# A change to a kernel

A Trainium2 kernel in raw Bass. Each change is traced through the code before it is run; then its result is given, and at the end why.

## The inputs

The reference program's inputs, by name, type and shape:

~~~text
x: float32 [128, 128, 512]
adj: float32 [128, 128, 128]
L0_gnn_Wq: float32 [512, 512]
L0_gnn_Wk: float32 [512, 512]
L0_gnn_Wv: float32 [512, 512]
L0_gnn_Wo: float32 [512, 512]
L1_gnn_router_w: float32 [512, 4]
L1_gnn_router_b: float32 [4]
L1_gnn_expert_w: float32 [4, 512, 512]
L1_gnn_bn_gamma: float32 [4, 512]
L1_gnn_bn_beta: float32 [4, 512]
~~~

## The kernel

This version passes the check below. Parts that the changes do not touch are left out, as marked.

~~~python
from contextlib import ExitStack
import concourse.bass as bass
from concourse import mybir
from concourse.alu_op_type import AluOpType as ALU
F32 = mybir.dt.float32
F32R = mybir.dt.float32r
I32 = mybir.dt.int32
ACT = mybir.ActivationFunctionType
AX = mybir.AxisListType
P = 128
HEADS = 16
EPS = 1e-5
def graph_block_program(nc, x, xT, adj, adjT, wqT, wkT, wvT, woT, router_w, router_b, expert_w,
                        gamma, beta, out):
    B, N, D = x.shape
    E = router_w.shape[2]
    C = D // P
    HPC = HEADS // C
    HD = D // HEADS
    HALF_SCALE = 0.5 * float(D) ** -0.5
    assert N == P and HD == 32 and B % 4 == 0 and B >= 20
    x1_dram = nc.dram_tensor("x1_scratch", (P, B, D), F32, kind="Internal").ap()
    expert_hi_dram = nc.dram_tensor("expert_hi_scratch", (E, P, C, D), F32, kind="Internal").ap()
    expert_lo_dram = nc.dram_tensor("expert_lo_scratch", (E, P, C, D), F32, kind="Internal").ap()
    conv_dram = nc.dram_tensor("conv_scratch", (P, B, D), F32, kind="Internal").ap()
    with ExitStack() as ctx:
        def sem(name):
            return ctx.enter_context(nc.semaphore(name))
        expert_of = ctx.enter_context(nc.sbuf_tensor("expert_of", [1, B], I32))
        square_sum = ctx.enter_context(nc.sbuf_tensor("square_sum", [P, E * D], F32))
        conv_sum = ctx.enter_context(nc.sbuf_tensor("conv_sum", [P, E * C], F32))
        ident = ctx.enter_context(nc.sbuf_tensor("ident", [P, P], F32))
        constants = ctx.enter_context(nc.sbuf_tensor("constants", [P, 2], F32))
        ones, minus_half = constants[:, 0:1], constants[:, 1:2]
        bank = [ctx.enter_context(nc.psum_tensor(f"bank{i}", [P, 512], F32)) for i in range(8)]
        ps_scores, ps_turned = bank[0:2], bank[2:4]
        ps_a, ps_b, ps_c, ps_small = bank[4:8]
        p1 = ExitStack()
        def sb(name, shape, dt=F32):
            return p1.enter_context(nc.sbuf_tensor(name, shape, dt))
# ... lines 41 to 72 left out
        stats, mean_var, var_eps, rstd = norm[:, 0:6], norm[:, 6:8], norm[:, 8:9], norm[:, 9:10]
# ... lines 74 to 100 left out
        turned = sem("turned")
# ... lines 102 to 129 left out
        stats_taken = sem("stats_taken")
        stats_joined = sem("stats_joined")
        var_ready = sem("var_ready")
# ... lines 133 to 145 left out
        SLOT_LOOP_START, SLOT_LOOP_END, SLOT_END = 8, B - 8, B + 6
        def run_slots(eng, slot, first):
            for t in range(first, SLOT_LOOP_START):
                slot(t // 4, t % 4, lambda b: 0 <= b < B)
            with eng.Fori(SLOT_LOOP_START // 4, SLOT_LOOP_END // 4, 1) as i:
                for u in range(4):
                    slot(i, u, lambda b: True)
            for t in range(SLOT_LOOP_END, SLOT_END):
                slot(t // 4, t % 4, lambda b: 0 <= b < B)
        def wait(eng, s, value):
            if not isinstance(value, int) or value > 0:
                eng.wait_ge(s, value)
        def half(i, u, k=0):
            return i * 2 + (u + k) // 2
        def quarter(i, u, k=0):
            return i + (u + k) // 4
        def pv_mod(u, k, m):
            return (u + k) % m
        Y = P + 2
        READY = 5 + E
# ... lines 166 to 169 left out
            def load_xT(pair):
                wait(sp, x_split, pair)
                sp.dma_start(xT_in[:, :, :], xT[:, bass.ds(pair, 1), :].rearrange(
                    "p g (c n) -> p (g c) n", c=C)).then_inc(ld_xT, 16)
# ... lines 174 to 245 left out
        def _(pool):
            pool.memset(ident[:, :], 0.0).then_inc(pool_zeroed, 1)
            pool.memset(conv_sum[:, :], 0.0).then_inc(pool_ready, 1)
            pool.memset(adjT_in[:, :, :, P + 1:P + 2], 1.0 / N).then_inc(pool_ready, 1)
            pool.memset(ones[:, :], 1.0).then_inc(pool_ready, 1)
            pool.memset(minus_half[:, :], -0.5).then_inc(pool_ready, 1)
            for e in range(E):
                pool.memset(rank[:, e:e + 1], float(E - e)).then_inc(pool_ready, 1)
            pool.wait_ge(pool_zeroed, 1)
            pool.affine_select(out=ident[:, :], in_=ident[:, :], compare_op=ALU.not_equal, fill=1.0,
                               base=0, pattern=[[-1, P]], channel_multiplier=1).then_inc(pool_ready, 1)
            pool.wait_ge(pool_ready, READY - 1)
            def split_xT(pair, par):
                wait(pool, ld_xT, 16 * (pair + 1))
                wait(pool, v_done, 2 * pair - 2)
                wait(pool, qk_done, C * (pair - 1))
                pool.sem_inc(pool_passed)
                pool.tensor_copy(xT_hi[:, par, :, :], xT_in[:, :, :]).then_inc(x_rounded, 1)
                wait(pool, x_rounded, pair + 1)
                pool.tensor_tensor(xT_lo[:, par, :, :], xT_in[:, :, :],
                                   xT_hi[:, par, :, :].bitcast(F32), ALU.subtract).then_inc(x_split, 1)
            def slot(i, u, live):
                t = i * 4 + u
                if u % 2 == 0:
                    pair = half(i, u) + 2
                    if live(2 * pair):
                        split_xT(pair, (u // 2) % 2)
                if live(t - 2):
                    wait(pool, var_ready, t - 1)
                    pool.tensor_tensor(rstd[:, :], var_eps[:, :], minus_half[:, 0:1],
                                       ALU.pow).then_inc(rstd_made, 1)
                b = t - 4
                if live(b):
                    wait(pool, expert_known, b + 1)
                    e = pool.value_load(expert_of[0:1, bass.ds(b, 1)], min_val=0, max_val=E - 1)
                    wait(pool, stats_added, b)
                    acc = conv_sum[:, bass.ds(e * C, C)]
                    pool.tensor_tensor(acc, acc, sums[:, :, 0], ALU.add).then_inc(stats_added, 1)
                b = t - 5
                if live(b):
                    if isinstance(b, int) and b == 0:
                        pool.wait_ge(squares_cleared, 1)
                    e = pool.value_load(expert_of[0:1, bass.ds(b, 1)], min_val=0, max_val=E - 1)
                    wait(pool, squared, b + 1)
                    wait(pool, squares_added, b)
                    acc = square_sum[:, bass.ds(e * D, D)]
                    pool.tensor_tensor(acc, acc, square[:, :], ALU.add).then_inc(squares_added, 1)
            run_slots(pool, slot, -4)
        @block.tensor
        def _(pe):
            def mm(dst, lhsT, rhs, start, stop):
                return pe.matmul(dst, lhsT, rhs, start=start, stop=stop)
            def mm3(dst, lhs, rhs):
                n = len(lhs)
                for i, ((lh, ll), (rh, rl)) in enumerate(zip(lhs, rhs)):
                    mm(dst, lh, rh, i == 0, False)
                    mm(dst, lh, rl, False, False)
                    last = mm(dst, ll, rh, False, i == n - 1)
                return last
            pe.wait_ge(pool_ready, READY)
            pe.wait_ge(w_split, 3)
            def slot(i, u, live):
# ... lines 308 to 310 left out
                def scores(c):
                    b = t
                    if not live(b):
                        return
                    if c == 0:
                        wait(pe, qk_split, b + 1)
                    wait(pe, biased, C * b + c - 1)
                    mm3(ps_scores[c % 2][:, :], [(q_hi[:, c, :], q_lo[:, c, :])],
                        [(k_hi[:, c, :, :].rearrange("p h m -> p (h m)"),
                          k_lo[:, c, :, :].rearrange("p h m -> p (h m)"))]).then_inc(scores_done, 1)
                def project_qk(c, dst):
                    nxt, npar = pair + 1, (par + 1) % 2
                    if not live(2 * nxt):
                        return
                    wait(pe, x_split, nxt + 1)
                    for i, k in enumerate("qk"):
                        last = mm3(dst[:, i * 2 * P:(i + 1) * 2 * P],
                                   [(w_hi[k][:, j, c * P:(c + 1) * P], w_lo[k][:, j, c * P:(c + 1) * P])
                                    for j in range(C)],
                                   [(xT_hi[:, npar, j, :], xT_lo[:, npar, j, :]) for j in range(C)])
                    last.then_inc(qk_done, 1)
                def turn(c):
                    b = t - 1
                    if not live(b):
                        return
                    if c == 0:
                        wait(pe, normalised, b + 1)
                    wait(pe, probT_copied, C * b + c - 1)
                    for h in range(HPC):
                        last = pe.transpose(ps_turned[c % 2][:, h * P:(h + 1) * P],
                                            prob[:, pv_mod(u, -1, 2), HPC * c + h, :], ident[:, :])
                    last.then_inc(turned, 1)
                def times_v(c):
                    b = t - 1
# ... lines 345 to 354 left out
                    if c == C - 1:
                        last.then_inc(pv_done, 1)
                scores(0)
                scores(1)
# ... lines 359 to 376 left out
                if live(b):
# ... lines 378 to 380 left out
                    for c in range(C):
                        last = mm(ps_small[0:1, P + 2:P + 2 + E], sums[:, c, 1:2],
                                  rw[:, c, :], c == 0, c == C - 1)
                    last.then_inc(router_done, 1)
                b = t + 2
                if live(b):
# ... lines 387 to 410 left out
                if live(b):
# ... lines 412 to 420 left out
                    for c in range(C):
                        last = mm(ps_a[:, :], yT_hi[:, y2, c, :], expert_lo[:, c, :], False, c == C - 1)
                    last.then_inc(conv_done, 1)
                b = t - 3
                if live(b):
# ... lines 426 to 433 left out
                    for c in range(C):
                        lhsT = x1[:, p4 % 2, c * P:(c + 1) * P]
                        dst = ps_c[:, c * Y:(c + 1) * Y] if c < C - 1 else ps_small[:, 0:Y]
                        last = mm(dst, lhsT, adjT_in[:, p4 // 2, p4 % 2, :], True, True)
                    last.then_inc(y_done, 1)
            run_slots(pe, slot, -2)
        @block.scalar
        def _(act):
            act.wait_ge(consts_set, HPC)
            def slot(i, u, live):
# ... lines 444 to 447 left out
                if live(b):
                    wait(act, y_done, b + 1)
                    wait(act, conv_done, b - 1)
                    act.activation(yT_hi[:, u % 2, 0:C - 1, :], ps_c[:, 0:(C - 1) * Y].rearrange(
                        "p (c n) -> p c n", c=C - 1)[:, :, 0:P], ACT.Copy)
                    act.activation(yT_hi[:, u % 2, C - 1, :], ps_small[:, 0:P], ACT.Copy).then_inc(y_rounded, 1)
                def copy_qk(c, src):
                    if live(2 * nxt):
                        wait(act, qk_done, C * nxt + c + 1)
                        wait(act, scores_done, 2 * C * (nxt - 1))
                        act.activation(qk[:, npar, c, :, :].rearrange("p k n -> p (k n)"), src[:, :],
                                       ACT.Copy).then_inc(qk_copied, 1)
                def copy_turned(c):
                    if live(t - 1):
                        wait(act, turned, C * (t - 1) + c + 1)
                        wait(act, pv_done, t - 1)
                        act.activation(probT[:, HPC * c:HPC * (c + 1), :].rearrange("p h n -> p (h n)"),
                                       ps_turned[c % 2][:, :], ACT.Copy).then_inc(probT_copied, 1)
                copy_qk((2 * u) % C, ps_a)
                copy_qk((2 * u) % C + 1, ps_b)
# ... lines 468 to 470 left out
                if live(b):
# ... lines 472 to 475 left out
                    for h in range(HPC):
                        last = act.activation(k_hi[:, :, h, :], qk[:, dpar, :, 1, side * P:side * P + P],
                                              ACT.Copy, scale=head_rows[:, h:h + 1])
                    last.then_inc(qk_rounded, 1)
                if live(t + 2):
                    wait(act, v_done, t + 3)
                    wait(act, pv_done, t - 1)
                    act.activation(v[:, pv_mod(u, 2, 4), :], ps_a[:, :], ACT.Copy).then_inc(v_copied, 1)
                copy_turned(2)
                copy_turned(3)
                def exps(h0, h1):
                    if live(t):
                        for h in range(h0, h1):
                            last = act.activation(prob[:, u % 2, h, :], prob[:, u % 2, h, :], ACT.Exp,
                                                  bias=neg_max2[:, u % 2, h:h + 1], scale=2.0,
                                                  accum_out=row_sum[:, u % 2, h:h + 1])
                        if h1 == HEADS:
                            last.then_inc(exp_done, 1)
                if live(t):
                    wait(act, abs_found, t + 1)
# ... lines 496 to 498 left out
                if live(b):
                    wait(act, pv_done, b + 1)
                    wait(act, proj_done, b)
                    act.activation(oT_hi[:, :, :].rearrange("p c n -> p (c n)"), ps_c[:, :],
                                   ACT.Copy).then_inc(oT_rounded, 1)
                exps(6, 12)
                b = t - 5
                if live(b):
                    p2 = (u + 1) % 2
                    wait(act, conv_done, b + 1)
                    if not isinstance(t, int) or b // 2 > 0:
                        wait(act, st_conv[p2], 16 * half(i, u, -5))
                    act.activation(conv[:, p2, :], ps_a[:, :], ACT.Copy).then_inc(conv_copied, 1)
                    wait(act, squares_added, b)
                    act.activation(square[:, :], ps_a[:, :], ACT.Square).then_inc(squared, 1)
# ... lines 514 to 516 left out
        def _(dve):
# ... lines 518 to 533 left out
            def split_expert(e):
                dve.wait_ge(ld_expert, 16 * (e + 1))
                if e:
                    dve.wait_ge(st_expert, 32 * e)
                hi = expert_hi[:, :, :].rearrange("p c d -> p (c d)")
                dve.tensor_copy(hi, square_sum[:, :]).then_inc(expert_rounded, 1)
                dve.wait_ge(expert_rounded, e + 1)
                dve.tensor_tensor(expert_lo[:, :, :].rearrange("p c d -> p (c d)"), square_sum[:, :],
                                  hi.bitcast(F32), ALU.subtract).then_inc(expert_split, 1)
                if e == E - 1:
                    dve.wait_ge(expert_split, E)
                    dve.memset(square_sum[:, :], 0.0).then_inc(squares_cleared, 1)
            def slot(i, u, live):
                t = i * 4 + u
                pair, par = half(i, u), u // 2
                b4 = t - 4
                def bias(c):
                    if live(t):
                        wait(dve, scores_done, C * t + c + 1)
                        if c == 0:
                            wait(dve, ld_adj[par], 16 * (quarter(i, u) + 1))
                            wait(dve, turned, C * (t - 1))
                        dve.scalar_tensor_tensor(
                            out=prob[:, u % 2, HPC * c:HPC * (c + 1), :],
                            in0=ps_scores[c % 2][:, :].rearrange("p (h m) -> p h m", h=HPC),
                            scalar=HALF_SCALE,
                            in1=adj_in[:, par, u % 2, :].unsqueeze(1).to_broadcast([P, HPC, P]),
                            op0=ALU.mult, op1=ALU.add).then_inc(biased, 1)
                bias(0)
                bias(1)
                b = t - 1
                if live(b):
                    p2 = pv_mod(u, -1, 2)
                    wait(dve, exp_done, b + 1)
                    dve.reciprocal(inv_sum[:, :], row_sum[:, p2, :]).then_inc(sum_inverted, 1)
                    wait(dve, sum_inverted, b + 1)
                    dve.scalar_tensor_tensor(out=inv_sum[:, :], in0=abs_max[:, p2, :], scalar=0.0,
                                             in1=inv_sum[:, :], op0=ALU.not_equal,
                                             op1=ALU.mult).then_inc(zero_rows_out, 1)
                    wait(dve, zero_rows_out, b + 1)
                    dve.tensor_tensor(prob[:, p2, :, :], prob[:, p2, :, :],
                                      inv_sum[:, :].unsqueeze(2).to_broadcast([P, HEADS, P]),
                                      ALU.mult).then_inc(normalised, 1)
                if live(b4):
                    wait(dve, y_rounded, b4 + 1)
# ... lines 579 to 588 left out
                if live(t):
                    wait(dve, biased, C * (t + 1))
                    dve.tensor_reduce(neg_max2[:, u % 2, :], prob[:, u % 2, :, :], AX.X, ALU.max,
                                      negate=True).then_inc(max_found, 1)
                    wait(dve, max_found, t + 1)
                    dve.tensor_scalar(neg_max2[:, u % 2, :], neg_max2[:, u % 2, :], 2.0, None,
                                      ALU.mult).then_inc(max_doubled, 1)
                b = b4
                if live(b):
                    wait(dve, router_done, b + 1)
                    dve.tensor_tensor(logits[:, :], ps_small[0:1, P + 2:P + 2 + E], rb[:, :],
                                      ALU.add).then_inc(logits_made, 1)
                    wait(dve, logits_made, b + 1)
                    dve.tensor_reduce(top[:, :], logits[:, :], AX.X, ALU.max).then_inc(top_found, 1)
                    wait(dve, top_found, b + 1)
                    dve.scalar_tensor_tensor(out=ranked[:, :], in0=logits[:, :], scalar=top[:, :],
                                             in1=rank[:, :], op0=ALU.is_ge,
                                             op1=ALU.mult).then_inc(ranked_made, 1)
                    wait(dve, ranked_made, b + 1)
                    dve.tensor_reduce(best[:, :], ranked[:, :], AX.X, ALU.max).then_inc(best_found, 1)
                    wait(dve, best_found, b + 1)
                    dve.tensor_scalar(neg_best[:, :], best[:, :], 1.0, -1.0, ALU.max,
                                      ALU.mult).then_inc(best_negated, 1)
                    wait(dve, best_negated, b + 1)
                    dve.tensor_scalar(expert_of[:, bass.ds(b, 1)], neg_best[:, :], float(E), None,
                                      ALU.add).then_inc(expert_known, 1)
                if live(t):
                    dve.tensor_reduce(abs_max[:, u % 2, :], prob[:, u % 2, :, :], AX.X, ALU.max,
                                      apply_absolute_value=True).then_inc(abs_found, 1)
                b = t + 1
                if live(b):
# ... lines 620 to 623 left out
                    for h in range(HPC):
                        last = dve.scalar_tensor_tensor(
                            out=k_lo[:, :, h, :], in0=qk[:, dpar, :, 1, side * P:side * P + P],
                            scalar=head_rows[:, h:h + 1], in1=k_hi[:, :, h, :].bitcast(F32),
                            op0=ALU.mult, op1=ALU.subtract)
                    last.then_inc(qk_split, 1)
                if isinstance(t, int) and -1 <= t <= E - 2:
                    split_expert(t + 1)
                b = t - 2
                if live(b):
                    p2 = u % 2
                    wait(dve, proj_done, b + 1)
                    wait(dve, ld_x[p2], 16 * (half(i, u, -2) + 1))
                    wait(dve, y_done, b - 1)
                    if not isinstance(t, int) or b // 2 > 0:
                        wait(dve, st_x1[p2], 16 * half(i, u, -2))
                    dve.tensor_tensor(x1[:, p2, :], ps_b[:, :], x_in[:, p2, :],
                                      ALU.add).then_inc(residual_added, 1)
                    wait(dve, residual_added, b + 1)
                    dve.bn_stats(stats[:, :], x1[:, p2, :]).then_inc(stats_taken, 1)
                b = t - 1
                if live(b):
# ... lines 646 to 650 left out
                if live(t - 2):
                    wait(dve, stats_taken, t - 1)
                b = t - 3
                if live(b):
                    p4 = pv_mod(u, -3, 4)
                    wait(dve, ld_adjT[p4 // 2], 16 * (quarter(i, u, -3) + 1))
                    dve.tensor_reduce(adjT_in[:, p4 // 2, p4 % 2, P:P + 1], adjT_in[:, p4 // 2, p4 % 2, 0:P],
                                      AX.X, ALU.add).then_inc(rows_summed, 1)
                if live(t - 2):
                    dve.bn_aggr(mean_var[:, :], stats[:, :]).then_inc(stats_joined, 1)
                    b = t - 2
                    wait(dve, stats_joined, b + 1)
                    dve.tensor_scalar(var_eps[:, :], mean_var[:, 1:2], EPS, None,
                                      ALU.add).then_inc(var_ready, 1)
                b = t - 2
                if live(b):
                    wait(dve, rstd_made, b + 1)
                    dve.tensor_scalar(x1[:, u % 2, :], x1[:, u % 2, :], mean_var[:, 0:1], rstd[:, :],
                                      ALU.subtract, ALU.mult).then_inc(x1_ready, 1)
            run_slots(dve, slot, -2)
        phase_one.close()
        p1.close()
        phase_two(nc, ctx, locals())
def phase_two(nc, ctx, v):
    (B, D, E, C, N) = (v[k] for k in ("B", "D", "E", "C", "N"))
    out, x1_dram, conv_dram = v["out"], v["x1_dram"], v["conv_dram"]
    minus_half = v["minus_half"]
    ident = v["ident"]
    ones, expert_of = v["ones"], v["expert_of"]
    square_sum, conv_sum, bank = v["square_sum"], v["conv_sum"], v["bank"]
    G = 4
    NG = B // G
    RING = 8 if NG % 8 == 0 and NG > 8 else 4
    assert NG % RING == 0 and NG > RING
    def sb(name, shape, dt=F32):
        return ctx.enter_context(nc.sbuf_tensor(name, shape, dt))
    def sem(name):
        return ctx.enter_context(nc.semaphore(name))
    experts = sb("experts", [P, E * C * D])
    bn_scale = sb("bn_scale", [P, E * D])
    bn_shift = sb("bn_shift", [P, E * D])
    gamma_t = sb("gamma_t", [P, E, C])
    beta_t = sb("beta_t", [P, E, C])
    mean_t = sb("mean_t", [P, E, C])
    mean_sq_t = sb("mean_sq_t", [P, E, C])
    var_t = sb("var_t", [P, E, C])
    inv_std_t = sb("inv_std_t", [P, E, C])
    scale_t = sb("scale_t", [P, E, C])
    shift_t = sb("shift_t", [P, E, C])
    number = sb("number", [1, B])
    is_expert = sb("is_expert", [1, E, B])
    graphs = sb("graphs", [1, E])
    nodes = sb("nodes", [P, E])
    inv_nodes = sb("inv_nodes", [P, E])
    conv_in = sb("conv_in", [P, RING, G, D])
    x1_in = sb("x1_in", [P, RING, G, D])
    stats = sb("stats2", [P, G, 6])
    mean_var = sb("mean_var2", [P, 2, G, 2])
    var_eps = sb("var_eps2", [P, 2, G])
    rstd = sb("rstd2", [P, 2, G])
    shift = sb("shift2", [P, 2, G])
    ld_bn = sem("ld_bn")
    ld_experts = sem("ld_experts")
    ld_g = [sem(f"ld_g{i}") for i in range(RING)]
    st_g = [sem(f"st_g{i}") for i in range(RING)]
    summed = sem("summed")
    counted = sem("counted")
    var_known = sem("var_known")
    inverted = sem("inverted")
    table_step = sem("table_step")
    columns_ready = sem("columns_ready")
    spread = sem("spread")
    table_ready = sem("table_ready")
    dve_passed = sem("dve_passed")
    scaled = sem("scaled")
    shifted = sem("shifted")
    joined = sem("joined")
    stats_taken = sem("stats_taken2")
    stats_joined = sem("stats_joined2")
    var_ready = sem("var_ready2")
    rstd_made = sem("rstd_made2")
    shift_made = sem("shift_made2")
    finished = sem("finished")
    def run_groups(eng, group):
        for r in range(RING):
            group(0, r)
        with eng.Fori(1, NG // RING, 1) as k:
            for r in range(RING):
                group(k, r)
    block = ctx.enter_context(nc.Block())
    @block.sync
    def _(sp):
        sp.dma_start(experts[:, :], v["expert_w"]).then_inc(ld_experts, 16)
        sp.dma_start(gamma_t[:, :, :], v["gamma"]).then_inc(ld_bn, 16)
        sp.dma_start(beta_t[:, :, :], v["beta"]).then_inc(ld_bn, 16)
        def load(k, r):
            g = k * RING + r
            if not isinstance(k, int) or k > 0:
                sp.wait_ge(st_g[r], k * 16)
            sp.dma_start(conv_in[:, r, :, :], conv_dram[:, bass.ds(g * G, G), :]).then_inc(ld_g[r], 16)
            sp.dma_start(x1_in[:, r, :, :], x1_dram[:, bass.ds(g * G, G), :]).then_inc(ld_g[r], 16)
        run_groups(sp, load)
    @block.tensor
    def _(pe):
        for e in range(E):
            for j in range(C):
                pe.matmul(bank[0][:, e * C + j:e * C + j + 1],
                          square_sum[:, e * D + j * P:e * D + (j + 1) * P], ones[:, :], start=True, stop=True)
        pe.wait_ge(counted, 1)
        pe.matmul(bank[2][:, 0:E], ones[0:1, :].to_broadcast([1, P]), graphs[:, :], start=True, stop=True)
        pe.wait_ge(ld_experts, 16)
        for e in range(E):
            for j in range(C):
                for c in range(C):
                    row = (e * C + c) * D + j * P
                    last = pe.matmul(bank[1][:, e * C + j:e * C + j + 1], experts[:, row:row + P],
                                     conv_sum[:, e * C + c:e * C + c + 1], start=(c == 0), stop=(c == C - 1))
        last.then_inc(summed, 1)
        pe.wait_ge(columns_ready, 1)
        for table in range(2):
            for e in range(E):
                for j in range(C):
                    column = (scale_t, shift_t)[table][:, e, j:j + 1]
                    last = pe.matmul(bank[4 * table + e][:, j * P:(j + 1) * P],
                                     column.to_broadcast([P, P]), ident[:, :], start=True, stop=True)
                last.then_inc(spread, 1)
    @block.gpsimd
    def _(pool):
        pool.wait_ge(var_known, 1)
        pool.tensor_tensor(inv_std_t[:, :, :], var_t[:, :, :], minus_half[:, :].unsqueeze(2).to_broadcast(
            [P, E, C]), ALU.pow).then_inc(inverted, 1)
        pool.wait_ge(table_ready, 2 * E)
        def root(g, p2):
            pool.wait_ge(var_ready, g + 1)
            if not isinstance(g, int) or g > 1:
                pool.wait_ge(finished, g - 1)
            pool.tensor_tensor(rstd[:, p2, :], var_eps[:, p2, :], minus_half[:, :].to_broadcast([P, G]),
                               ALU.pow).then_inc(rstd_made, 1)
        def group(k, r):
            g = k * RING + r
            pool.wait_ge(ld_g[r], (k + 1) * 32)
            for j in range(G):
                e = pool.value_load(expert_of[0:1, bass.ds(g * G + j, 1)], min_val=0, max_val=E - 1)
                pool.tensor_tensor(conv_in[:, r, j, :], conv_in[:, r, j, :],
                                   bn_scale[:, bass.ds(e * D, D)], ALU.mult).then_inc(scaled, 1)
            if not isinstance(g, int) or g > 0:
                root(g - 1, (r - 1) % 2)
        run_groups(pool, group)
        root(NG - 1, (NG - 1) % 2)
    @block.scalar
    def _(act):
        for table in range(2):
            for e in range(E):
                act.wait_ge(spread, table * E + e + 1)
                act.activation((bn_scale, bn_shift)[table][:, e * D:(e + 1) * D], bank[4 * table + e][:, :],
                               ACT.Copy).then_inc(table_ready, 1)
        def group(k, r):
            g = k * RING + r
            act.wait_ge(shift_made, g + 1)
            for j in range(G):
                last = act.activation(x1_in[:, r, j, :], x1_in[:, r, j, :], ACT.Identity,
                                      bias=shift[:, r % 2, j:j + 1], scale=rstd[:, r % 2, j:j + 1])
            last.then_inc(finished, 1)
            act.wait_ge(finished, g + 1)
            act.dma_start(out[bass.ds(g * G, G), :, :].rearrange("b n d -> n b d"),
                          x1_in[:, r, :, :]).then_inc(st_g[r], 16)
        run_groups(act, group)
        for r in range(RING):
            act.wait_ge(st_g[r], 16 * (NG // RING))
    @block.vector
    def _(dve):
        steps = [0]
        def step(ins):
            steps[0] += 1
            ins.then_inc(table_step, 1)
            dve.wait_ge(table_step, steps[0])
        per_node = inv_nodes[:, :].unsqueeze(2).to_broadcast([P, E, C])
        step(dve.tensor_copy(number[:, :], expert_of[:, :]))
        for e in range(E):
            step(dve.tensor_scalar(is_expert[:, e, :], number[:, :], float(e), None, ALU.is_equal))
        dve.tensor_reduce(graphs[:, :], is_expert[:, :, :], AX.X, ALU.add).then_inc(counted, 1)
        dve.wait_ge(summed, 1)
        step(dve.tensor_scalar(nodes[:, :], bank[2][:, 0:E], float(N), 1.0, ALU.mult, ALU.max))
        step(dve.reciprocal(inv_nodes[:, :], nodes[:, :]))
        dve.wait_ge(ld_bn, 32)
        step(dve.tensor_tensor(mean_t[:, :, :], bank[1][:, 0:E * C].rearrange("p (e c) -> p e c", e=E),
                               per_node, ALU.mult))
        step(dve.tensor_tensor(mean_sq_t[:, :, :], mean_t[:, :, :], mean_t[:, :, :], ALU.mult))
        step(dve.tensor_tensor(var_t[:, :, :], bank[0][:, 0:E * C].rearrange("p (e c) -> p e c", e=E),
                               per_node, ALU.mult))
        step(dve.tensor_tensor(var_t[:, :, :], var_t[:, :, :], mean_sq_t[:, :, :], ALU.subtract))
        dve.tensor_scalar(var_t[:, :, :], var_t[:, :, :], EPS, None, ALU.add).then_inc(var_known, 1)
        dve.wait_ge(inverted, 1)
        step(dve.tensor_tensor(scale_t[:, :, :], gamma_t[:, :, :], inv_std_t[:, :, :], ALU.mult))
        step(dve.tensor_tensor(mean_t[:, :, :], mean_t[:, :, :], scale_t[:, :, :], ALU.mult))
        dve.tensor_tensor(shift_t[:, :, :], beta_t[:, :, :], mean_t[:, :, :],
                          ALU.subtract).then_inc(columns_ready, 1)
        dve.wait_ge(table_ready, 2 * E)
        def finish_stats(g, p2):
            dve.wait_ge(rstd_made, g + 1)
            if not isinstance(g, int) or g > 1:
                dve.wait_ge(finished, g - 1)
            dve.scalar_tensor_tensor(out=shift[:, p2, :], in0=mean_var[:, p2, :, 0], scalar=-1.0,
                                     in1=rstd[:, p2, :], op0=ALU.mult, op1=ALU.mult).then_inc(shift_made, 1)
        def group(k, r):
            g = k * RING + r
            for j in range(G):
                n = g * G + j
                e = dve.value_load(expert_of[0:1, bass.ds(n, 1)], min_val=0, max_val=E - 1)
                dve.wait_ge(scaled, n + 1)
                dve.tensor_tensor(conv_in[:, r, j, :], conv_in[:, r, j, :],
                                  bn_shift[:, bass.ds(e * D, D)], ALU.add).then_inc(shifted, 1)
            for j in range(G):
                dve.wait_ge(shifted, g * G + j + 1)
                dve.scalar_tensor_tensor(out=x1_in[:, r, j, :], in0=conv_in[:, r, j, :], scalar=0.0,
                                         in1=x1_in[:, r, j, :], op0=ALU.max,
                                         op1=ALU.add).then_inc(joined, 1)
            for j in range(G):
                dve.wait_ge(joined, g * G + j + 1)
                dve.bn_stats(stats[:, j, :], x1_in[:, r, j, :]).then_inc(stats_taken, 1)
            if not isinstance(g, int) or g > 0:
                finish_stats(g - 1, (r - 1) % 2)
            dve.wait_ge(stats_taken, (g + 1) * G)
            dve.sem_inc(dve_passed)
            for j in range(G):
                dve.bn_aggr(mean_var[:, r % 2, j, :], stats[:, j, :]).then_inc(stats_joined, 1)
            dve.wait_ge(stats_joined, (g + 1) * G)
            dve.tensor_scalar(var_eps[:, r % 2, :], mean_var[:, r % 2, :, 1], EPS, None,
                              ALU.add).then_inc(var_ready, 1)
        run_groups(dve, group)
        finish_stats(NG - 1, (NG - 1) % 2)
def kernel(x, adj, L0_gnn_Wq, L0_gnn_Wk, L0_gnn_Wv, L0_gnn_Wo, L1_gnn_router_w, L1_gnn_router_b,
           L1_gnn_expert_w, L1_gnn_bn_gamma, L1_gnn_bn_beta):
    import numpy as np
    import concourse.bacc as bacc
    from concourse.bass_utils import run_bass_kernel_spmd
    x, adj = np.asarray(x), np.asarray(adj)
    B, N, D = x.shape
    E = L1_gnn_bn_gamma.shape[0]
    C = D // P
    def weight(w):
        w = np.asarray(w).T.reshape(C, P, D)
        return w.transpose(1, 0, 2).reshape(P, C * D)
    arrays = {
        "x": x,
        "xT": x.reshape(B // 2, 2 * N, C, P).transpose(3, 0, 2, 1).reshape(P, B // 2, C * 2 * N),
        "adj": adj,
        "adjT": adj.transpose(2, 0, 1),
        "wqT": weight(L0_gnn_Wq), "wkT": weight(L0_gnn_Wk),
        "wvT": weight(L0_gnn_Wv), "woT": weight(L0_gnn_Wo),
        "router_w": np.asarray(L1_gnn_router_w).reshape(C, P, E).transpose(1, 0, 2),
        "router_b": np.asarray(L1_gnn_router_b),
        "expert_w": np.asarray(L1_gnn_expert_w).reshape(E, C, P, D).transpose(2, 0, 1, 3).reshape(P, E * C * D),
        "gamma": np.asarray(L1_gnn_bn_gamma).reshape(E, C, P).transpose(2, 0, 1),
        "beta": np.asarray(L1_gnn_bn_beta).reshape(E, C, P).transpose(2, 0, 1),
    }
    arrays = {k: np.ascontiguousarray(a) for k, a in arrays.items()}
    nc = bacc.Bacc("TRN2", target_bir_lowering=False, num_devices=1)
    ins = [nc.dram_tensor(k, a.shape, F32, kind="ExternalInput").ap() for k, a in arrays.items()]
    out = nc.dram_tensor("out", (B, N, D), F32, kind="ExternalOutput").ap()
    graph_block_program(nc, *ins, out)
    r = run_bass_kernel_spmd(nc, [arrays], core_ids=[0])
    return r.results[0]["out"]
~~~

## The check

Each version is built for the chip and then run in the instruction-level simulator with its race detector on. The run must end, and the outputs must be finite and agree with the reference within bounds. A version can fail by a data race, a semaphore race, a deadlock, NaN or inf, wrong values, a read of memory that it has not written, or a refusal by the build. The simulator fills memory that was never written with NaN and refuses most reads of bytes that still belong to an earlier tile.

## Change 1, to the kernel above

~~~diff
--- before.py
+++ after.py
@@ -681,22 +681,23 @@
     G = 4
     NG = B // G
     RING = 8 if NG % 8 == 0 and NG > 8 else 4
-    assert NG % RING == 0 and NG > RING
+    STORE_LAG = RING // 2
+    JOIN_LAG, FINAL_LAG = 2, 8
+    ACT_CHUNKS = 3
+    assert NG % RING == 0 and NG > RING and G == 4
     def sb(name, shape, dt=F32):
         return ctx.enter_context(nc.sbuf_tensor(name, shape, dt))
     def sem(name):
         return ctx.enter_context(nc.semaphore(name))
     experts = sb("experts", [P, E * C * D])
-    bn_scale = sb("bn_scale", [P, E * D])
-    bn_shift = sb("bn_shift", [P, E * D])
-    gamma_t = sb("gamma_t", [P, E, C])
-    beta_t = sb("beta_t", [P, E, C])
+    gamma_t = sb("gamma_t", [P, E * C])
+    beta_t = sb("beta_t", [P, E * C])
     mean_t = sb("mean_t", [P, E, C])
     mean_sq_t = sb("mean_sq_t", [P, E, C])
     var_t = sb("var_t", [P, E, C])
     inv_std_t = sb("inv_std_t", [P, E, C])
-    scale_t = sb("scale_t", [P, E, C])
-    shift_t = sb("shift_t", [P, E, C])
+    scale_t = sb("scale_t", [P, E * C])
+    shift_t = sb("shift_t", [P, E * C])
     number = sb("number", [1, B])
     is_expert = sb("is_expert", [1, E, B])
     graphs = sb("graphs", [1, E])
@@ -704,11 +705,13 @@
     inv_nodes = sb("inv_nodes", [P, E])
     conv_in = sb("conv_in", [P, RING, G, D])
     x1_in = sb("x1_in", [P, RING, G, D])
+    bnT = sb("bnT", [P, G, C, P])
     stats = sb("stats2", [P, G, 6])
     mean_var = sb("mean_var2", [P, 2, G, 2])
     var_eps = sb("var_eps2", [P, 2, G])
-    rstd = sb("rstd2", [P, 2, G])
-    shift = sb("shift2", [P, 2, G])
+    rstd = sb("rstd2", [P, 4, G])
+    shift = sb("shift2", [P, 4, G])
+    ps_turned, ps_back = bank[4:8], bank[0:4]
     ld_bn = sem("ld_bn")
     ld_experts = sem("ld_experts")
     ld_g = [sem(f"ld_g{i}") for i in range(RING)]
@@ -719,11 +722,10 @@
     inverted = sem("inverted")
     table_step = sem("table_step")
     columns_ready = sem("columns_ready")
-    spread = sem("spread")
-    table_ready = sem("table_ready")
-    dve_passed = sem("dve_passed")
-    scaled = sem("scaled")
-    shifted = sem("shifted")
+    turned = sem("turned2")
+    act_scaled = sem("act_scaled")
+    dve_scaled = sem("dve_scaled")
+    turned_back = sem("turned_back")
     joined = sem("joined")
     stats_taken = sem("stats_taken2")
     stats_joined = sem("stats_joined2")
@@ -731,25 +733,54 @@
     rstd_made = sem("rstd_made2")
     shift_made = sem("shift_made2")
     finished = sem("finished")
-    def run_groups(eng, group):
+    def run_graphs(eng, graph, lag):
+        for s in range(RING * G):
+            graph(0, s, lambda n: n >= 0)
+        with eng.Fori(1, NG // RING, 1) as k:
+            for s in range(RING * G):
+                graph(k, s, lambda n: True)
+        for s in range(lag):
+            graph(NG // RING, s, lambda n: n < B)
+    def run_groups(eng, group, lag):
         for r in range(RING):
-            group(0, r)
+            group(0, r, lambda g: g >= 0)
         with eng.Fori(1, NG // RING, 1) as k:
             for r in range(RING):
-                group(k, r)
+                group(k, r, lambda g: True)
+        for r in range(lag):
+            group(NG // RING, r, lambda g: g < NG)
+    def place(s, lag):
+        at = (s - lag) % (RING * G)
+        return at // G, at % G
     block = ctx.enter_context(nc.Block())
     @block.sync
     def _(sp):
         sp.dma_start(experts[:, :], v["expert_w"]).then_inc(ld_experts, 16)
-        sp.dma_start(gamma_t[:, :, :], v["gamma"]).then_inc(ld_bn, 16)
-        sp.dma_start(beta_t[:, :, :], v["beta"]).then_inc(ld_bn, 16)
-        def load(k, r):
+        sp.dma_start(gamma_t[:, :], v["gamma"].rearrange("p e c -> p (e c)")).then_inc(ld_bn, 16)
+        sp.dma_start(beta_t[:, :], v["beta"].rearrange("p e c -> p (e c)")).then_inc(ld_bn, 16)
+        def group(k, r, live):
             g = k * RING + r
-            if not isinstance(k, int) or k > 0:
-                sp.wait_ge(st_g[r], k * 16)
-            sp.dma_start(conv_in[:, r, :, :], conv_dram[:, bass.ds(g * G, G), :]).then_inc(ld_g[r], 16)
-            sp.dma_start(x1_in[:, r, :, :], x1_dram[:, bass.ds(g * G, G), :]).then_inc(ld_g[r], 16)
-        run_groups(sp, load)
+            if live(g):
+                if not isinstance(k, int) or k > 0:
+                    sp.wait_ge(st_g[r], k * 16)
+                sp.dma_start(conv_in[:, r, :, :], conv_dram[:, bass.ds(g * G, G), :]).then_inc(ld_g[r], 16)
+                sp.dma_start(x1_in[:, r, :, :], x1_dram[:, bass.ds(g * G, G), :]).then_inc(ld_g[r], 16)
+            if live(g - STORE_LAG):
+                b, r2 = g - STORE_LAG, (r - STORE_LAG) % RING
+                sp.wait_ge(finished, (b + 1) * G)
+                sp.dma_start(out[bass.ds(b * G, G), :, :].rearrange("b n d -> n b d"),
+                             x1_in[:, r2, :, :]).then_inc(st_g[r2], 16)
+        def first_then_rest(g):
+            return 0 <= g < NG
+        for r in range(RING):
+            group(0, r, first_then_rest)
+        with sp.Fori(1, NG // RING, 1) as k:
+            for r in range(RING):
+                group(k, r, lambda g: True)
+        for r in range(STORE_LAG):
+            group(NG // RING, r, first_then_rest)
+        for r in range(RING):
+            sp.wait_ge(st_g[r], 16 * (NG // RING))
     @block.tensor
     def _(pe):
         for e in range(E):
@@ -767,56 +798,63 @@
                                      conv_sum[:, e * C + c:e * C + c + 1], start=(c == 0), stop=(c == C - 1))
         last.then_inc(summed, 1)
         pe.wait_ge(columns_ready, 1)
-        for table in range(2):
-            for e in range(E):
-                for j in range(C):
-                    column = (scale_t, shift_t)[table][:, e, j:j + 1]
-                    last = pe.matmul(bank[4 * table + e][:, j * P:(j + 1) * P],
-                                     column.to_broadcast([P, P]), ident[:, :], start=True, stop=True)
-                last.then_inc(spread, 1)
+        def graph(k, s, live):
+            n, (r, j) = k * (RING * G) + s, place(s, 0)
+            if live(n):
+                if j == 0:
+                    pe.wait_ge(ld_g[r], (k + 1) * 32)
+                if live(n - G):
+                    pe.wait_ge(act_scaled, n - G + 1)
+                    pe.wait_ge(dve_scaled, n - G + 1)
+                for c in range(C):
+                    last = pe.transpose(ps_turned[j][:, c * P:(c + 1) * P],
+                                        conv_in[:, r, j, c * P:(c + 1) * P], ident[:, :])
+                last.then_inc(turned, 1)
+            m, (_, j) = n - 1, place(s, 1)
+            if live(m):
+                pe.wait_ge(act_scaled, m + 1)
+                pe.wait_ge(dve_scaled, m + 1)
+                if live(m - G):
+                    pe.wait_ge(joined, m - G + 1)
+                for c in range(C):
+                    last = pe.transpose(ps_back[j][:, c * P:(c + 1) * P], bnT[:, j, c, :], ident[:, :])
+                last.then_inc(turned_back, 1)
+        run_graphs(pe, graph, 1)
     @block.gpsimd
     def _(pool):
         pool.wait_ge(var_known, 1)
         pool.tensor_tensor(inv_std_t[:, :, :], var_t[:, :, :], minus_half[:, :].unsqueeze(2).to_broadcast(
             [P, E, C]), ALU.pow).then_inc(inverted, 1)
-        pool.wait_ge(table_ready, 2 * E)
-        def root(g, p2):
+        def group(k, r, live):
+            g = k * RING + r
             pool.wait_ge(var_ready, g + 1)
-            if not isinstance(g, int) or g > 1:
-                pool.wait_ge(finished, g - 1)
-            pool.tensor_tensor(rstd[:, p2, :], var_eps[:, p2, :], minus_half[:, :].to_broadcast([P, G]),
+            if live(g - 4):
+                pool.wait_ge(finished, (g - 4) * G + G)
+            pool.tensor_tensor(rstd[:, r % 4, :], var_eps[:, r % 2, :], minus_half[:, :].to_broadcast([P, G]),
                                ALU.pow).then_inc(rstd_made, 1)
-        def group(k, r):
-            g = k * RING + r
-            pool.wait_ge(ld_g[r], (k + 1) * 32)
-            for j in range(G):
-                e = pool.value_load(expert_of[0:1, bass.ds(g * G + j, 1)], min_val=0, max_val=E - 1)
-                pool.tensor_tensor(conv_in[:, r, j, :], conv_in[:, r, j, :],
-                                   bn_scale[:, bass.ds(e * D, D)], ALU.mult).then_inc(scaled, 1)
-            if not isinstance(g, int) or g > 0:
-                root(g - 1, (r - 1) % 2)
-        run_groups(pool, group)
-        root(NG - 1, (NG - 1) % 2)
+        run_groups(pool, group, 0)
     @block.scalar
     def _(act):
-        for table in range(2):
-            for e in range(E):
-                act.wait_ge(spread, table * E + e + 1)
-                act.activation((bn_scale, bn_shift)[table][:, e * D:(e + 1) * D], bank[4 * table + e][:, :],
-                               ACT.Copy).then_inc(table_ready, 1)
-        def group(k, r):
-            g = k * RING + r
-            act.wait_ge(shift_made, g + 1)
-            for j in range(G):
-                last = act.activation(x1_in[:, r, j, :], x1_in[:, r, j, :], ACT.Identity,
-                                      bias=shift[:, r % 2, j:j + 1], scale=rstd[:, r % 2, j:j + 1])
-            last.then_inc(finished, 1)
-            act.wait_ge(finished, g + 1)
-            act.dma_start(out[bass.ds(g * G, G), :, :].rearrange("b n d -> n b d"),
-                          x1_in[:, r, :, :]).then_inc(st_g[r], 16)
-        run_groups(act, group)
-        for r in range(RING):
-            act.wait_ge(st_g[r], 16 * (NG // RING))
+        act.wait_ge(columns_ready, 1)
+        def graph(k, s, live):
+            n, (r, j) = k * (RING * G) + s, place(s, 0)
+            if live(n):
+                act.wait_ge(turned, n + 1)
+                if live(n - G):
+                    act.wait_ge(turned_back, n - G + 1)
+                e = act.value_load(expert_of[0:1, bass.ds(n, 1)], min_val=0, max_val=E - 1)
+                for c in range(ACT_CHUNKS):
+                    last = act.activation(bnT[:, j, c, :], ps_turned[j][:, c * P:(c + 1) * P], ACT.Identity,
+                                          bias=shift_t[:, bass.ds(e * C + c, 1)],
+                                          scale=scale_t[:, bass.ds(e * C + c, 1)])
+                last.then_inc(act_scaled, 1)
+            m, (r, j) = n - FINAL_LAG, place(s, FINAL_LAG)
+            if live(m):
+                if j == 0:
+                    act.wait_ge(shift_made, k + 1 if False else (k * RING + (s - FINAL_LAG) // G) + 1)
+                act.activation(x1_in[:, r, j, :], x1_in[:, r, j, :], ACT.Identity, bias=shift[:, r % 4, j:j + 1],
+                               scale=rstd[:, r % 4, j:j + 1]).then_inc(finished, 1)
+        run_graphs(act, graph, FINAL_LAG)
     @block.vector
     def _(dve):
         steps = [0]
@@ -824,6 +862,8 @@
             steps[0] += 1
             ins.then_inc(table_step, 1)
             dve.wait_ge(table_step, steps[0])
+        def wide(t):
+            return t[:, :].rearrange("p (e c) -> p e c", e=E)
         per_node = inv_nodes[:, :].unsqueeze(2).to_broadcast([P, E, C])
         step(dve.tensor_copy(number[:, :], expert_of[:, :]))
         for e in range(E):
@@ -841,44 +881,49 @@
         step(dve.tensor_tensor(var_t[:, :, :], var_t[:, :, :], mean_sq_t[:, :, :], ALU.subtract))
         dve.tensor_scalar(var_t[:, :, :], var_t[:, :, :], EPS, None, ALU.add).then_inc(var_known, 1)
         dve.wait_ge(inverted, 1)
-        step(dve.tensor_tensor(scale_t[:, :, :], gamma_t[:, :, :], inv_std_t[:, :, :], ALU.mult))
-        step(dve.tensor_tensor(mean_t[:, :, :], mean_t[:, :, :], scale_t[:, :, :], ALU.mult))
-        dve.tensor_tensor(shift_t[:, :, :], beta_t[:, :, :], mean_t[:, :, :],
+        step(dve.tensor_tensor(wide(scale_t), wide(gamma_t), inv_std_t[:, :, :], ALU.mult))
+        step(dve.tensor_tensor(mean_t[:, :, :], mean_t[:, :, :], wide(scale_t), ALU.mult))
+        dve.tensor_tensor(wide(shift_t), wide(beta_t), mean_t[:, :, :],
                           ALU.subtract).then_inc(columns_ready, 1)
-        dve.wait_ge(table_ready, 2 * E)
-        def finish_stats(g, p2):
+        dve.wait_ge(columns_ready, 1)
+        def finish_stats(g, r, live):
             dve.wait_ge(rstd_made, g + 1)
-            if not isinstance(g, int) or g > 1:
-                dve.wait_ge(finished, g - 1)
-            dve.scalar_tensor_tensor(out=shift[:, p2, :], in0=mean_var[:, p2, :, 0], scalar=-1.0,
-                                     in1=rstd[:, p2, :], op0=ALU.mult, op1=ALU.mult).then_inc(shift_made, 1)
-        def group(k, r):
-            g = k * RING + r
-            for j in range(G):
-                n = g * G + j
+            if live(g - 4):
+                dve.wait_ge(finished, (g - 4) * G + G)
+            dve.scalar_tensor_tensor(out=shift[:, r % 4, :], in0=mean_var[:, r % 2, :, 0], scalar=-1.0,
+                                     in1=rstd[:, r % 4, :], op0=ALU.mult, op1=ALU.mult).then_inc(shift_made, 1)
+        def graph(k, s, live):
+            n, (r, j) = k * (RING * G) + s, place(s, 0)
+            if live(n):
+                dve.wait_ge(turned, n + 1)
+                if live(n - G):
+                    dve.wait_ge(turned_back, n - G + 1)
                 e = dve.value_load(expert_of[0:1, bass.ds(n, 1)], min_val=0, max_val=E - 1)
-                dve.wait_ge(scaled, n + 1)
-                dve.tensor_tensor(conv_in[:, r, j, :], conv_in[:, r, j, :],
-                                  bn_shift[:, bass.ds(e * D, D)], ALU.add).then_inc(shifted, 1)
-            for j in range(G):
-                dve.wait_ge(shifted, g * G + j + 1)
-                dve.scalar_tensor_tensor(out=x1_in[:, r, j, :], in0=conv_in[:, r, j, :], scalar=0.0,
-                                         in1=x1_in[:, r, j, :], op0=ALU.max,
-                                         op1=ALU.add).then_inc(joined, 1)
-            for j in range(G):
-                dve.wait_ge(joined, g * G + j + 1)
+                for c in range(ACT_CHUNKS, C):
+                    last = dve.tensor_scalar(bnT[:, j, c, :], ps_turned[j][:, c * P:(c + 1) * P],
+                                             scale_t[:, bass.ds(e * C + c, 1)], shift_t[:, bass.ds(e * C + c, 1)],
+                                             ALU.mult, ALU.add)
+                last.then_inc(dve_scaled, 1)
+            m, (r, j) = n - JOIN_LAG, place(s, JOIN_LAG)
+            g = k * RING + (s - JOIN_LAG) // G
+            if live(m):
+                dve.wait_ge(turned_back, m + 1)
+                dve.scalar_tensor_tensor(out=x1_in[:, r, j, :], in0=ps_back[j][:, :], scalar=0.0,
+                                         in1=x1_in[:, r, j, :], op0=ALU.max, op1=ALU.add).then_inc(joined, 1)
+                dve.wait_ge(joined, m + 1)
                 dve.bn_stats(stats[:, j, :], x1_in[:, r, j, :]).then_inc(stats_taken, 1)
-            if not isinstance(g, int) or g > 0:
-                finish_stats(g - 1, (r - 1) % 2)
-            dve.wait_ge(stats_taken, (g + 1) * G)
-            dve.sem_inc(dve_passed)
-            for j in range(G):
-                dve.bn_aggr(mean_var[:, r % 2, j, :], stats[:, j, :]).then_inc(stats_joined, 1)
-            dve.wait_ge(stats_joined, (g + 1) * G)
-            dve.tensor_scalar(var_eps[:, r % 2, :], mean_var[:, r % 2, :, 1], EPS, None,
-                              ALU.add).then_inc(var_ready, 1)
-        run_groups(dve, group)
-        finish_stats(NG - 1, (NG - 1) % 2)
+                if j == G - 1:
+                    dve.wait_ge(stats_taken, m + 1)
+                    for i in range(G):
+                        last = dve.bn_aggr(mean_var[:, r % 2, i, :], stats[:, i, :])
+                    last.then_inc(stats_joined, 1)
+                    dve.wait_ge(stats_joined, g + 1)
+                    dve.tensor_scalar(var_eps[:, r % 2, :], mean_var[:, r % 2, :, 1], EPS, None,
+                                      ALU.add).then_inc(var_ready, 1)
+            m, (r, j) = n - JOIN_LAG - 2, place(s, JOIN_LAG + 2)
+            if live(m) and j == G - 1:
+                finish_stats(k * RING + (s - JOIN_LAG - 2) // G, r, live)
+        run_graphs(dve, graph, JOIN_LAG + 2)
 def kernel(x, adj, L0_gnn_Wq, L0_gnn_Wk, L0_gnn_Wv, L0_gnn_Wo, L1_gnn_router_w, L1_gnn_router_b,
            L1_gnn_expert_w, L1_gnn_bn_gamma, L1_gnn_bn_beta):
     import numpy as np
~~~

### Trace

1. The hunks, in order, except for GpSimd's.
   - Constants: `STORE_LAG = RING // 2`, `JOIN_LAG, FINAL_LAG = 2, 8`, `ACT_CHUNKS = 3`, `G == 4` asserted.
   - SBUF: `bn_scale` and `bn_shift` go. `gamma_t`, `beta_t`, `scale_t`, `shift_t` become `[P, E * C]`. `bnT` is added. `rstd` and `shift` go from 2 slots to 4.
   - PSUM: `ps_turned` is banks 4-7, `ps_back` banks 0-3.
   - Semaphores: `spread`, `table_ready`, `dve_passed`, `scaled`, `shifted` go; `turned`, `act_scaled`, `dve_scaled`, `turned_back` come.
   - Drivers: `run_graphs`, `run_groups` with lag, `place`.
   - Sync: flat gamma and beta loads; the stores move here from ACT.
   - PE: table spreading is replaced by forward and back transposes.
   - ACT: chunks 0-2 of the affine, then the final normalise.
   - DVE: chunk 3, join, statistics, shift.

2. Shapes and arithmetic. HEADS is 16 and HD is 32, so D = 512 and C = 4. `expert_w` chunking and `gamma` reshaped to (C, P) put feature c*128+p at partition p, column e*4+c. The forward transpose puts feature c*128+p on partition p, so `scale_t[:, e*C+c]` is the right per-partition scalar. The back transpose restores node rows with 512 columns, one bank exactly. `max(.,0)` plus x1 follows. The value matches the old `conv*scale+shift`.

3. Space. `bnT` is 4*4*128*4 = 8192 bytes per partition. The removed tables were 2*E*2048 bytes: 16 KiB at E = 4. Other growth is tens of bytes, so for that E the total falls; for E of 2 it grows only slightly.

4. Index drivers. Take RING 8, so 32 graphs per trip. First trip, PE, s = 0: n = 0 live, m = -1 not. Loop trip k = 1, s = 0: m = 31, `place(0,1)` gives (7,3), right. Tail s = 0: n = B fails `n < B`, m = B-1 passes. ACT, k = 1, s = 0: m = 24, r = 6, group wait 8-2+1 = 7, right. Its 8 tail steps cover B-8..B-1. DVE tail s = 3: m = B-1, j = 3, group k*RING-1, and `finish_stats` runs. With RING 4 the modulus is 16 and `r % 4` still equals g % 4. The odd `k + 1 if False else ...` always takes the second arm.

5. Does anything cycle? PE at n waits scaling of n-4, then turns n-1 back after scaling of n-1 and join of n-5. DVE at n needs `turned` n+1, back of n-4, then joins n-2 after back n-2. PE performs back n-2 in slot n-1. That closes forwards.
   Shift for g comes at DVE slot 4g+7, after Pool used `var_ready` from slot 4g+5. ACT asks for it at slot 4g+8, after scaling that graph. Pool's and DVE's `finished` wait for group g-4 is met by ACT slot 4g-5.

6. Sync with RING 4 is tightest. At g it loads g, then waits `finished` for all of g-2. The last of these is at ACT slot 4(g-2)+11 = 4g+3, which needs graphs through group g, already loaded. With g = 2: wait 4, ACT slot 11, group 2, loaded. The next load, g+1, needs the store of g-3, issued at slot g-1. In the tail g = NG, NG+1 only store. All stores are then waited for at 16*(NG/RING). No cycle.

7. Who orders x1_in, as DVE itself does not wait `ld_g`? PE waits `ld_g[r] >= (k+1)*32` for both loads before `turned`; DVE takes `turned` and later `turned_back`. At the other end, a reload waits `st_g`, the store waits `finished`, and that follows `shift_made`, `joined` and the PE reads of `conv_in`. The DMA count is a full 32 with no later load in flight, so the partial-increment hazard that the Trainium skill describes under DMA does not arise.

8. Ring reuse. Forward bank j: PE waits `act_scaled` and `dve_scaled` of n-4. Back bank j: `joined` of m-4. `bnT[:, j]`: both writers wait `turned_back` of n-4. `rstd` slot: `finished` for group g-4, whose ACT reads also follow the DVE shift. `shift` slot: the same wait. `var_eps` parity: DVE rewrites it for g after `finish_stats(g-2)` waited `rstd_made`. `mean_var` parity: read by DVE at slot 4g-1, rewritten at 4g+5. `stats`: the `stats_joined` wait precedes the next group's writes.

9. Only the last `bn_aggr` increments `stats_joined`; count g+1, one per group. The ScalarE/VectorE queues are strict FIFO, and the Trainium skill (PSUM) attaches an increment to completion of the producer; the consumer waits on the last of four in that queue. `dve_passed` was waited on by nobody printed, so its loss removes no ordering.

10. Banks at the seam. Banks 0-2 hold the prelude sums, read by DVE before `columns_ready`; PE waits that semaphore before its first transpose. The `spread` and `table_ready` waits disappear with the tables they guarded. ACT waits `columns_ready` before reading `scale_t` and `shift_t`; the `scale_t` write was already stepped. `bnT` is fully written (0-2 ACT, 3 DVE) before the back turn.

11. Are ACT and DVE on one bank together? ACT reads `ps_turned[j][:, 0:384]` and DVE reads columns 384-511, both released by `turned >= n+1`. Nothing orders the two reads. The Trainium skill's PSUM page says ScalarE-read with VectorE-read in one bank and quadrant raises `PSUM_COLLISION` on the chip, disjoint columns included. So this is a hardware hazard. Whether the simulator's detector counts a pair of reads as a conflict is not settled by any printed line: neither bytes nor a write are shared. It stays open.

12. Operand legality. DVE `tensor_scalar` has one PSUM tensor and two fp32 pointer scalars in SBUF, same dtype. ACT takes PSUM in, fp32 SBUF bias and scale. The join has one PSUM and one SBUF tensor. Pool touches only SBUF. What is new is that pointer scalars have a register column, `bass.ds(e * C + c, 1)`. The passing code uses register offsets for tensors, not for scalars; the Trainium skill does not say whether that is refused. The 2-D flattening gives a plain [P,1] slice.

13. Weighing. Counts, tails, slots and the store ring all close. Two things remain possible: the unordered ACT and DVE reads of one bank, and register-addressed pointer scalars. The first would rank as a data race if reads were counted, the second as a refusal. Neither gives wrong data by the printed lines in an instruction-level run. The riskiest new access is the shared `ps_turned[j]` read; its writes are fenced by `pe.wait_ge(act_scaled, n - G + 1)` and `pe.wait_ge(dve_scaled, n - G + 1)`. The forecast is a pass, with the bank conflict as the main doubt.

Verdict before the run: it passes the check (chance of passing: 69 in 100).

### Result

The version failed with a data race.

~~~text
PsumBankConflict: PSUM bank conflict (core 0): DVE READ(bank4) and the earlier Activation READ(bank4) both use PSUM bank 4, partitions 0-31, and nothing orders them: the earlier instruction is Activation instruction #4225 and engine DVE is only synchronized with Activation instructions through #4224.
Prior Instruction I-9128 : ACT Activation out=[dt.float32@bnT_set:[[2048, 128], [1, 128]]] in=[dt.float32@bank4_set:[[512, 128], [1, 128]], dt.float32@shift_t_set:R[Activation_tmp_9124][[16, 128], [1, 1]], dt.float32@scale_t_set:R[Activation_tmp_9126][[16, 128], [1, 1]], 0] func=ActivationFunctionType.Identity 
Current Instruction I-11886 : DVE TensorScalarPtr out=[dt.float32@bnT_set+384:[[2048, 128], [1, 128]]] in=[dt.float32@bank4_set+384:[[512, 128], [1, 128]], dt.float32@scale_t_set:R[DVE_tmp_11893][[16, 128], [1, 1]], dt.float32@shift_t_set:R[DVE_tmp_11895][[16, 128], [1, 1]]] op0=AluOpType.mult reverse0=False op1=AluOpType.add reverse1=False apply_transpose=False is_tensor_scalar_addr=False is_scalar_tensor_tensor=False is_tensor_tensor_scan=False negate_second_output=False  update:S[dve_scaled]++1
~~~

## Trying a fix

Step 11 found this pair. The prior line is ACT chunk 0 of `ps_turned[0]`, bank 4. The current line is DVE chunk 3, offset 384. DVE is synchronized through #4224, one short of #4225. An `act_scaled` wait for the same graph orders all four banks.

~~~diff
--- before.py
+++ after.py
@@ -900,4 +900,5 @@
                     dve.wait_ge(turned_back, n - G + 1)
                 e = dve.value_load(expert_of[0:1, bass.ds(n, 1)], min_val=0, max_val=E - 1)
+                dve.wait_ge(act_scaled, n + 1)
                 for c in range(ACT_CHUNKS, C):
                     last = dve.tensor_scalar(bnT[:, j, c, :], ps_turned[j][:, c * P:(c + 1) * P],
~~~

ACT increments `act_scaled` on its third chunk, so count n + 1 puts all its reads of bank 4 + j before DVE's. ACT's next read there follows `turned` for n + 4, which already waits `dve_scaled`. The new risk is a cycle: ACT asks for group g's shift in slot 4g + 8, after its scaling, and DVE makes it in slot 4g + 7, so none closes. A second fault hidden behind the first remains possible. Chance of passing: 85 in 100.

The patched version passed the check.

The pass confirms that ordering the two readers removes the reported conflict and that nothing it hid fails this check; the patched version was not run on a chip. The wait cures the fault, since ACT and DVE no longer read one bank unordered. It gives up the overlap of their scaling within a graph. The mirror wait, ACT on `dve_scaled` before its chunks, would order the pair too, but was not run.

## Why change 1 failed

The deciding rule is in the Trainium skill's PSUM page: two engines may not be in one bank and quadrant at once, reads against reads included, disjoint columns too. Before the change, the per-graph scaling worked on `conv_in` in SBUF, handed from Pool to DVE by `scaled`, and only ACT read the PSUM tables. A chip would be harmed when the reads overlap: the page reports `PSUM_COLLISION`, status 1004, and mostly wrong reader data. This kernel on a chip: not run.

The trace in hindsight. Step 11 rightly called the pair a hardware hazard, but left open whether the check counts it, since "neither bytes nor a write are shared". The message shows that the detector goes by bank and partitions, and that it counts two reads. The check's wording does not name bank conflicts, but the result reports this one as a data race.

Step 13 then weighed this as a doubt and forecast a pass; the forecast was wrong.

Its other worry, register-addressed pointer scalars (step 12), is unfounded for this check: the message prints such operands in both instructions, and the patched version keeps them and passes. The loss of `dve_passed`, which step 9 dismisses, did no harm under the check either, since the patched version passes without that semaphore. The slot and group numbers in steps 4 to 6 hold.

To carry over. When a change lets two of TensorE, ScalarE and VectorE use one PSUM bank in the same 32-partition quadrant, look for waits that order their accesses; disjoint columns and the absence of a write do not excuse them.
